# Two graph attention layers around a graph convolution, then a perceptron

A Trainium2 kernel in raw Bass, and a series of changes to it. Each change is traced through the code, then its result is given.

The kernel runs a graph network over 2048 rows as a sequence of blocks, each with one instruction stream per engine and explicit semaphores. Most blocks walk T = 16 row tiles through `staged_tiles`, which issues each stage with a lag and alternates two buffers by tile parity. In `build_attention`, ScalarE writes steps into `mask[b]`, VectorE takes the minimum with `adj_t`, and TensorE multiplies the masks with the split values that Pool prepares in `parts[u]`. VectorE then evacuates each chunk's sums into `hidden`. Counting semaphores such as `masks_used`, `parts_step` and `evac_step` order the producers and readers of each buffer, and `settle` adds an increment of `passed` after some waits.

## The inputs

The reference program's inputs, by name, type and shape:

~~~text
x: float32 [2048, 512]
adj: float32 [2048, 2048]
L0_gnn_W_seq: float32 [512, 512]
L0_gnn_a1: float32 [32]
L0_gnn_a2: float32 [32]
L0_gnn_W_out: float32 [512, 512]
L0_gnn_b_out: float32 [512]
L1_gnn_W: float32 [512, 512]
L1_gnn_b: float32 [512]
L3_gnn_W: float32 [8, 512, 64]
L3_gnn_a1: float32 [8, 64]
L3_gnn_a2: float32 [8, 64]
L3_gnn_W1: float32 [256, 512]
L3_gnn_b1: float32 [256]
L3_gnn_W2: float32 [128, 256]
L3_gnn_b2: float32 [128]
L3_gnn_W3: float32 [256, 128]
L3_gnn_b3: float32 [256]
L3_gnn_W4: float32 [512, 256]
L3_gnn_b4: float32 [512]
~~~

## The kernel

This version passes the check below. Parts that the changes do not touch are left out, as marked.

~~~python
from contextlib import ExitStack
import concourse.bass as bass
from concourse import mybir
F32 = mybir.dt.float32
BF16 = mybir.dt.bfloat16
F16 = mybir.dt.float16
ALU = mybir.AluOpType
ACT = mybir.ActivationFunctionType
AX_X = mybir.AxisListType.X
P = 128
N = 2048
T = N // P
D = 512
KT = D // P
EPS = 1e-5
SLOPE = 0.2
LO_SCALE = float(2**11)
STEP_SCALE = float(2**60)
JB = 4
NB = T // JB
RING = 4
def later(t, than=1):
    return not isinstance(t, int) or t > than
def col(x, t):
    return x[:, bass.ds(t, 1)]
def staged_tiles(eng, *stages):
    lags = [lag for lag, _ in stages]
    head = (max(lags) + 3) // 2 * 2
    tail = T + min(lags) - min(lags) % 2
    def step(base, q, checked):
        for lag, emit in stages:
            par = (q - lag) % 2
            pair = base + (q - lag - par) // 2
            if not checked or 0 <= 2 * pair + par < T:
                emit(2 * pair + par, pair, par)
    for s in range(head):
        step(s // 2, s % 2, True)
    with eng.Fori(head // 2, tail // 2) as i:
        for q in range(2):
            step(i, q, False)
    for s in range(tail, T + max(lags)):
        step(s // 2, s % 2, True)
class Mem:
    def __init__(self, nc, stack, prefix):
        self.nc, self.stack, self.prefix = nc, stack, prefix
    def sb(self, name, shape, dt=F32):
        return self.stack.enter_context(self.nc.sbuf_tensor(f"{self.prefix}_{name}", shape, dt))
    def ps(self, name, shape, dt=F32):
        return self.stack.enter_context(self.nc.psum_tensor(f"{self.prefix}_{name}", shape, dt))
    def sem(self, name):
        return self.stack.enter_context(self.nc.semaphore(f"{self.prefix}_{name}"))
class LayerNorm:
# ... lines 53 to 67 left out
    def vector(self, dve, x, t, par):
        nc = self.nc
        nc.vector.bn_stats(self.stats[par][:], x).then_inc(self.stats_done, 1)
        dve.wait_ge(self.stats_done, t + 1)
        self.consts["settle"](dve)
        nc.vector.bn_aggr(self.mean_var[par][:], self.stats[par][:]).then_inc(self.moments_done, 1)
        dve.wait_ge(self.moments_done, t + 1)
# ... lines 75 to 77 left out
    def pool(self, pool, t, par):
# ... lines 79 to 83 left out
        last = self.rstd[par]
        if self.row_factor is not None:
            nc.gpsimd.tensor_tensor(self.scale[par][:], self.rstd[par][:], col(self.row_factor, t),
                                    ALU.mult).then_inc(self.scale_done, 1)
# ... lines 88 to 95 left out
def load_tiles(sp, src, dst, loaded, used, used_lead=2):
    def load(t, pair, par):
        sp.dma_start(dst[par][:], src[t]).then_inc(loaded[par], 16)
    for par in range(2):
        load(par, 0, par)
    with sp.Fori(1, T // 2) as pair:
        for par in range(2):
            sp.wait_ge(used, 2 * pair + par - 1)
            load(2 * pair + par, pair, par)
def rows(x):
    return x.rearrange("(t p) d -> t p d", p=P)
def build_constants(nc, consts):
    with ExitStack() as stack:
        m = Mem(nc, stack, "const")
        filled = m.sem("filled")
        with nc.Block() as block:
            @block.gpsimd
            def _(pool):
                nc.gpsimd.memset(consts["neg_half"][:], -0.5)
                nc.gpsimd.memset(consts["ones_bf16"][:], 1.0)
                nc.gpsimd.memset(consts["ident"][:], 0.0).then_inc(filled, 1)
                pool.wait_ge(filled, 1)
                nc.gpsimd.affine_select(out=consts["ident"][:], in_=consts["ident"][:],
                                        compare_op=ALU.not_equal, fill=1.0, base=0, pattern=[[-1, P]],
                                        channel_multiplier=1)
def build_projection(nc, name, consts, x_src, w_dram, a12_dram, heads, keep, s1_dram, spare):
    dh = D // heads
    with ExitStack() as stack:
        m = Mem(nc, stack, name)
        w = m.sb("w", [P, KT, D])
        a12 = m.sb("a12", [P, 2, D])
        wa_terms = spare[:, 0:KT * D].rearrange("p (k n) -> p k n", k=KT)
        wa = m.sb("wa", [P, KT, 2 * heads])
        x = [m.sb(f"x{p}", [P, D]) for p in range(2)]
        h = [m.sb(f"h{p}", [P, D]) for p in range(2)]
        ht = [m.sb(f"ht{p}", [P, KT, P]) for p in range(2)]
        s12 = m.sb("s12", [P, T, 2 * heads])
        clipped = m.sb("clipped", [P, T, 2, heads])
        s1_rows = spare[0:heads, KT * D:KT * D + N]
        ps_t = [m.ps(f"ps_t{p}", [P, KT, P]) for p in range(2)]
# ... lines 136 to 153 left out
        with nc.Block() as block:
            @block.sync
            def _(sp):
                sp.dma_start(w[:], w_dram.rearrange("(k p) n -> p k n", p=P)).then_inc(w_loaded, 16)
                sp.dma_start(a12[:], a12_dram.unsqueeze(0).broadcast_to([P, 2, D])).then_inc(w_loaded, 16)
                load_tiles(sp, rows(x_src), x, x_loaded, h_ready)
                sp.wait_ge(rows_out, T)
                sp.dma_start(s1_dram, s1_rows).then_inc(s1_stored, 16)
                sp.wait_ge(s1_stored, 16)
            @block.gpsimd
            def _(pool):
                nc.gpsimd.memset(values[:, :, :, dh:dh + 1], 1.0).then_inc(ones_set, 1)
                staged_tiles(pool, (0, lambda t, pair, par: ln.pool(pool, t, par)))
            @block.scalar
            def _(act):
# ... lines 169 to 175 left out
                def rows_copy(t, pair, par):
                    act.wait_ge(projected, t + 1)
                    nc.scalar.copy(s1_rows[:, bass.ts(t, P)], ps_r[par][0:heads, 0:P]).then_inc(rows_out, 1)
                staged_tiles(act, (0, normed), (1, transposed_out), (2, rows_copy))
                act.wait_ge(values_out, T + 2)
                nc.scalar.activation(exp_s2[:, :, :, 0], s12[:, :, heads:], ACT.Exp)
# ... lines 182 to 187 left out
            def _(dve):
# ... lines 189 to 197 left out
                for s in range(2):
# ... lines 199 to 203 left out
                    nc.vector.tensor_reduce(wa[:, :, s * heads:(s + 1) * heads],
                                            wa_terms.rearrange("p k (h d) -> p k h d", h=heads),
                                            AX_X, ALU.add).then_inc(wa_ready, 1)
                dve.sem_inc(values_out, 2)
                staged_tiles(dve, (0, stats), (2, out))
                dve.wait_ge(values_out, T + 2)
                nc.vector.tensor_scalar(clipped[:, :, 0, :], s12[:, :, 0:heads], 0.0, None, ALU.min)
# ... lines 211 to 213 left out
            def _(pe):
# ... lines 215 to 236 left out
                pe.wait_ge(wa_ready, 2)
                staged_tiles(pe, (0, turn), (1, project))
def build_lonely_rows(nc, consts, adj_t, adj_loaded, lonely):
    CH = 512
# ... lines 241 to 247 left out
            def _(pe):
                pe.wait_ge(adj_loaded, 16 * NB)
                for c in range(N // CH):
                    for j in range(T):
                        mm = nc.tensor.matmul(ps_deg[:, c, :], consts["ones_bf16"][:],
                                              adj_t[:, j, c * CH:(c + 1) * CH],
                                              start=(j == 0), stop=(j == T - 1))
                    mm.then_inc(counted, 1)
            @block.vector
            def _(dve):
                for c in range(N // CH):
                    cols = slice(c * CH, (c + 1) * CH)
                    dve.wait_ge(counted, c + 1)
                    nc.vector.tensor_scalar(lonely[:, cols], ps_deg[:, c, :], 0.0, None,
                                            ALU.is_equal).then_inc(flagged, 1)
                    dve.wait_ge(flagged, c + 1)
                    nc.vector.tensor_tensor(adj_t[:, :, cols], adj_t[:, :, cols],
                                            lonely[:, cols].unsqueeze(1).broadcast_to([P, T, CH]), ALU.add)
def build_attention(nc, name, settle, heads, keep, adj_t, s1_dram, ring, hidden, mean_rows=None):
# ... lines 267 to 269 left out
    IT = 2048 // region
    CW = IT * P
    NCH = N // CW
    NEVAC = 6 if mean_rows is None else 8
    with ExitStack() as stack:
        m = Mem(nc, stack, name)
        left = [ring[:, RING * JB * CW:].bitcast(F32) if RING * JB * CW < ring.shape[1] else None]
        def small(name, shape):
            size = 1
            for n in shape[1:]:
                size *= n
            if left[0] is None or size > left[0].shape[1]:
                return m.sb(name, shape)[:]
            at, left[0] = left[0][:, 0:size], left[0][:, size:]
# ... lines 284 to 289 left out
        JV = 4
# ... lines 291 to 300 left out
        masks_used = m.sem("masks_used")
        parts_step = m.sem("parts_step")
        parts_ready = m.sem("parts_ready")
        psum_free = m.sem("psum_free")
        evac_step = m.sem("evac_step")
        values, exp_s2, step_bias, row_exps = keep["values"], keep["exp_s2"], keep["step_bias"], keep["row_exps"]
        HC = 2 * NCH
        def head_pairs(eng, body):
            body(0, True)
            with eng.Fori(1, heads // 2) as pair:
                body(pair, False)
        with nc.Block() as block:
            @block.sync
            def _(sp):
                def body(pair, first):
                    for k in range(HC):
                        g = pair * HC + k
                        head, c = 2 * pair + k // NCH, k % NCH
                        if not first or k >= 2:
                            sp.wait_ge(steps_ready, NB * (g - 1))
                        sp.dma_start(s1_wide[k % 2][:],
                                     s1_dram[bass.ds(head, 1), c * CW:(c + 1) * CW].broadcast_to([P, CW])
                                     ).then_inc(s1_loaded[k % 2], 16)
                head_pairs(sp, body)
            @block.gpsimd
            def _(pool):
                NP = 5 * (T // JV)
                def body(pair, first):
                    for u in range(2):
                        head = 2 * pair + u
                        if not first:
                            pool.wait_ge(masks_used, NB * NCH * (head - 1))
                        for v in range(T // JV):
                            js = slice(v * JV, (v + 1) * JV)
                            base = NP * head + 5 * v
                            def part(n):
                                return parts[u][:, js, :].rearrange("p j (s n c) -> p j s n c", s=3, n=3)[:, :, 0::2, n, :]
                            if not first or u or v:
                                pool.wait_ge(parts_step, base)
                                settle(pool)
                            nc.gpsimd.tensor_tensor(
                                weighted[:],
                                values[:, js, head, :].unsqueeze(2).broadcast_to([P, JV, 2, c1]),
                                exp_s2[:, js, head, :].unsqueeze(3).broadcast_to([P, JV, 2, c1]),
                                ALU.mult).then_inc(parts_step, 1)
                            pool.wait_ge(parts_step, base + 1)
                            settle(pool)
                            nc.gpsimd.tensor_copy(part(0), weighted[:]).then_inc(parts_step, 1)
                            pool.wait_ge(parts_step, base + 2)
                            nc.gpsimd.tensor_tensor(rest[:], weighted[:], part(0), ALU.subtract).then_inc(parts_step, 1)
                            pool.wait_ge(parts_step, base + 3)
                            settle(pool)
                            nc.gpsimd.tensor_copy(part(1), rest[:]).then_inc(parts_step, 1)
                            pool.wait_ge(parts_step, base + 4)
                            nc.gpsimd.tensor_tensor(part(2), rest[:], part(1), ALU.subtract).then_inc(parts_step, 1)
                        pool.wait_ge(parts_step, NP * (head + 1))
                        settle(pool)
                        nc.gpsimd.tensor_scalar(parts[u][:, :, 3 * c1:6 * c1], parts[u][:, :, 6 * c1:9 * c1],
                                                -1.0, 1.0, ALU.mult, ALU.mult).then_inc(parts_ready, 1)
                head_pairs(pool, body)
            @block.scalar
            def _(act):
                def body(pair, first):
                    for k in range(HC):
                        head = 2 * pair + k // NCH
                        g = pair * HC + k
                        act.wait_ge(s1_loaded[k % 2], 16 * (pair * NCH + k // 2 + 1))
                        settle(act)
                        for b in range(NB):
                            if not first or k >= 1:
                                act.wait_ge(masks_used, NB * (g - 1) + b + 1)
                                settle(act)
                            for q in range(JB):
                                j = b * JB + q
                                op = nc.scalar.activation(mask[b][:, q, :], s1_wide[k % 2][:], ACT.Relu,
                                                          bias=step_bias[:, j, bass.ds(head, 1)],
                                                          scale=STEP_SCALE)
                            op.then_inc(steps_ready, 1)
                head_pairs(act, body)
            @block.vector
            def _(dve):
                def make_masks(pair, k, b):
                    c = k % NCH
                    g = pair * HC + k
                    dve.wait_ge(steps_ready, NB * g + b + 1)
                    nc.vector.tensor_tensor(mask[b], mask[b],
                                            adj_t[:, b * JB:(b + 1) * JB, c * CW:(c + 1) * CW],
                                            ALU.min).then_inc(masks_ready, 1)
                def evacuate(pair, k):
                    c = k % NCH
                    head = 2 * pair + k // NCH
                    g = pair * HC + k
                    its = slice(c * IT, (c + 1) * IT)
                    base = NEVAC * g
                    done = [0]
                    def link(op):
                        op.then_inc(evac_step, 1)
                        done[0] += 1
                        return base + done[0]
                    wide = [P, IT, c1]
                    if not isinstance(base, int) or base > 0:
                        dve.wait_ge(evac_step, base)
                    dve.wait_ge(masks_used, NB * (g + 1))
                    sums = ps[k % 2][:, :, 0:6 * c1].rearrange("p i (s n c) -> p i s c n", s=2, n=3)
                    link(nc.vector.tensor_reduce(sum_a[:], sums[:, :, 0], AX_X, ALU.add))
                    op = nc.vector.tensor_reduce(sum_b[:], sums[:, :, 1], AX_X, ALU.add)
                    op.then_inc(psum_free, 1)
                    dve.wait_ge(evac_step, base + 1)
                    link(nc.vector.tensor_tensor(sum_a[:], sum_a[:],
                                                 row_exps[:, its, 0, bass.ds(head, 1)].broadcast_to(wide), ALU.mult))
                    dve.wait_ge(psum_free, g + 3)
                    at = link(nc.vector.tensor_tensor(sum_b[:], sum_b[:],
                                                      row_exps[:, its, 1, bass.ds(head, 1)].broadcast_to(wide), ALU.mult))
                    dve.wait_ge(evac_step, at)
                    at = link(nc.vector.tensor_tensor(num_den[:], sum_a[:], sum_b[:], ALU.add))
                    if mean_rows is not None:
                        lonely_col, all_rows = mean_rows
                        dve.wait_ge(evac_step, at)
                        link(nc.vector.tensor_tensor(sum_a[:], lonely_col[:, its].unsqueeze(2).broadcast_to(wide),
                                                     all_rows[:, bass.ds(head, 1), :].broadcast_to(wide), ALU.mult))
                        dve.wait_ge(evac_step, at + 1)
                        at = link(nc.vector.tensor_tensor(num_den[:], num_den[:], sum_a[:], ALU.add))
                    dve.wait_ge(evac_step, at)
                    at = link(nc.vector.reciprocal(recip[:], num_den[:, :, dh:dh + 1]))
                    dve.wait_ge(evac_step, at)
                    at = link(nc.vector.tensor_tensor(hidden[:, its, bass.ds(head * dh, dh)], num_den[:, :, 0:dh],
                                                      recip[:].broadcast_to([P, IT, dh]), ALU.mult))
                    assert done[0] == NEVAC
                def body(pair, first):
                    for k in range(HC):
                        for b in range(NB):
                            make_masks(pair, k, b)
                            if b == 1 and k >= 1:
                                evacuate(pair, k - 1)
                            if b == 1 and k == 0 and not first:
                                evacuate(pair - 1, HC - 1)
                dve.sem_inc(psum_free, 2)
                head_pairs(dve, body)
                evacuate(heads // 2 - 1, HC - 1)
            @block.tensor
            def _(pe):
                def body(pair, first):
                    for k in range(HC):
                        g = pair * HC + k
# ... lines 445 to 482 left out
def build_attention_out(nc, consts, x_src, x_dst, hidden, w_dram, b_dram, h_parts, adj_t, lonely):
    with ExitStack() as stack:
# ... lines 485 to 505 left out
        y_ready = m.sem("y_ready")
        low_ready = m.sem("low_ready")
        exp_ready = m.sem("exp_ready")
        x_added = m.sem("x_added")
        x1_ready = m.sem("x1_ready")
        h_ready = m.sem("h_ready")
        with nc.Block() as block:
            @block.sync
            def _(sp):
                sp.dma_start(w[:], w_dram.rearrange("(k p) n -> p k n", p=P)).then_inc(w_loaded, 16)
                sp.dma_start(bias[:], b_dram.unsqueeze(0).broadcast_to([P, D])).then_inc(w_loaded, 16)
                load_tiles(sp, rows(x_src), x, x_loaded, x_added)
            @block.gpsimd
            def _(pool):
                def pick(t, pair, par):
                    if later(t):
                        pool.wait_ge(turned, t - 1)
                    consts["settle"](pool)
                    nc.gpsimd.tensor_copy(g[par][:], hidden[:, t, :]).then_inc(g_ready, 1)
                def store(t, pair, par):
                    pool.wait_ge(x1_ready, t + 1)
                    pool.dma_start(rows(x_dst)[t], x1[par][:]).then_inc(x1_stored[par], 16)
                staged_tiles(pool, (0, pick), (3, lambda t, pair, par: ln.pool(pool, t, par)), (3, store))
                for par in range(2):
                    pool.wait_ge(x1_stored[par], 16 * (T // 2))
            @block.tensor
            def _(pe):
                def turn(t, pair, par):
                    pe.wait_ge(g_ready, t + 1)
                    for k in range(KT):
                        mm = nc.tensor.transpose(ps_t[par][:, k, :], g[par][:, k * P:(k + 1) * P],
                                                 consts["ident"][:])
                    mm.then_inc(turned, 1)
                def project(t, pair, par):
                    pe.wait_ge(gt_ready, t + 1)
                    if later(t):
                        pe.wait_ge(y_ready, t - 1)
                    for k in range(KT):
                        mm = nc.tensor.matmul(ps_y[par][:], gt[par][:, k, :], w[:, k, :],
                                              start=(k == 0), stop=(k == KT - 1))
                    mm.then_inc(projected, 1)
                pe.wait_ge(w_loaded, 32)
                staged_tiles(pe, (0, turn), (1, project))
            @block.scalar
            def _(act):
                def turned_out(t, pair, par):
                    act.wait_ge(turned, t + 1)
                    nc.scalar.copy(gt[par][:], ps_t[par][:]).then_inc(gt_ready, 1)
                def exp_low(t, pair, par):
                    act.wait_ge(low_ready, t + 1)
                    nc.scalar.activation(low[par][:], low[par][:], ACT.Exp).then_inc(exp_ready, 1)
                def normed(t, pair, par):
                    if later(t):
                        act.wait_ge(split.rest_ready, t - 1)
                    ln.scalar(act, h[par][:], x1[par][:], t, par).then_inc(h_ready, 1)
                staged_tiles(act, (0, turned_out), (1, exp_low), (2, normed),
                             (3, lambda t, pair, par: split.scalar(act, t, par)))
            @block.vector
            def _(dve):
                def biased(t, pair, par):
                    dve.wait_ge(projected, t + 1)
                    nc.vector.tensor_tensor(y[par][:], ps_y[par][:], bias[:], ALU.add).then_inc(y_ready, 1)
                    dve.wait_ge(y_ready, t + 1)
                    nc.vector.tensor_scalar(low[par][:], y[par][:], 0.0, None, ALU.min).then_inc(low_ready, 1)
                    dve.wait_ge(x_loaded[par], 16 * (pair + 1))
                    dve.wait_ge(low_ready, t + 1)
                    nc.vector.scalar_tensor_tensor(out=y[par][:], in0=y[par][:], scalar=0.0, in1=x[par][:],
                                                   op0=ALU.max, op1=ALU.add).then_inc(x_added, 1)
                def residual(t, pair, par):
                    dve.wait_ge(exp_ready, t + 1)
                    dve.wait_ge(x_added, t + 1)
                    if later(t):
                        dve.wait_ge(x1_stored[par], 16 * pair)
                        dve.wait_ge(h_ready, t - 1)
                    nc.vector.scalar_tensor_tensor(out=x1[par][:], in0=low[par][:], scalar=-1.0, in1=y[par][:],
                                                   op0=ALU.add, op1=ALU.add).then_inc(x1_ready, 1)
                    dve.wait_ge(x1_ready, t + 1)
                    ln.vector(dve, x1[par][:], t, par)
                def halves(t, pair, par):
                    dve.wait_ge(h_ready, t + 1)
                    if later(t):
                        dve.wait_ge(split.done, t - 1)
                    split.vector(dve, h[par][:], t, par)
                def restore(t, pair, par):
                    nc.vector.tensor_tensor(adj_t[:, t, :], adj_t[:, t, :], lonely[:], ALU.subtract)
                dve.wait_ge(w_loaded, 32)
                staged_tiles(dve, (0, biased), (1, residual), (2, halves), (2, restore))
class AdjacencyProduct:
    def __init__(self, nc, m, matrix, parts):
# ... lines 595 to 611 left out
    def scalar(self, act, t, par, scale=1.0 / LO_SCALE):
        act.wait_ge(self.summed, t + 1)
        if later(t):
            act.wait_ge(self.joined, t - 1)
        if isinstance(scale, float):
            op = self.nc.scalar.mul(self.lo_scaled[par][:], self.lo[par][:], scale)
        else:
# ... lines 619 to 625 left out
def build_linear_layer(nc, consts, x_src, x_dst, wt_dram, b_dram, adj_dram, adj_t, h_parts, sym, stats, adj_copy):
    with ExitStack() as stack:
# ... lines 628 to 651 left out
        with nc.Block() as block:
            @block.sync
            def _(sp):
                sp.dma_start(w[:], wt_dram.rearrange("(k p) n -> p k n", p=P)).then_inc(w_loaded, 16)
                sp.dma_start(bias[:], b_dram.unsqueeze(0).broadcast_to([P, D])).then_inc(w_loaded, 16)
                load_tiles(sp, rows(x_src), x, x_loaded, x2_ready)
            @block.gpsimd
            def _(pool):
                def fetch(t, pair, par):
                    if later(t, 0):
                        pool.wait_ge(adj_counted, t)
                        pool.wait_ge(sym_ready, t)
                    pool.dma_start(adj_rows[:], rows(adj_dram)[t]).then_inc(adj_loaded, 16)
                def store(t, pair, par):
                    pool.wait_ge(x2_ready, t + 1)
                    pool.dma_start(rows(x_dst)[t], x2[par][:]).then_inc(x2_stored[par], 16)
                staged_tiles(pool, (0, fetch), (2, store))
                for par in range(2):
                    pool.wait_ge(x2_stored[par], 16 * (T // 2))
                pool.wait_ge(deg_step, 1)
                nc.gpsimd.tensor_tensor(stats["dinv"][:], stats["deg"][:],
                                        consts["neg_half"][:, 0:1].broadcast_to([P, T]), ALU.pow)\
                    .then_inc(deg_step, 1)
            @block.tensor
            def _(pe):
# ... lines 677 to 690 left out
                pe.wait_ge(w_loaded, 32)
                staged_tiles(pe, (0, lambda t, pair, par: prod.tensor(pe, t, par, range(0, T // 2))), (1, turn),
                             (0, lambda t, pair, par: prod.tensor(pe, t, par, range(T // 2, T))), (1, project))
            @block.scalar
            def _(act):
                def turned_out(t, pair, par):
                    act.wait_ge(turned, t + 1)
                    nc.scalar.copy(aggt[par][:], ps_t[par][:]).then_inc(aggt_ready, 1)
                def count(t, pair, par):
                    act.wait_ge(adj_loaded, 16 * (t + 1))
                    nc.scalar.activation(adj_copy[:], adj_rows[:], ACT.Copy,
                                         accum_out=col(stats["neighbours"], t)).then_inc(adj_counted, 1)
                staged_tiles(act, (1, turned_out), (0, lambda t, pair, par: prod.scalar(act, t, par)), (0, count))
            @block.vector
            def _(dve):
# ... lines 706 to 729 left out
                dve.wait_ge(w_loaded, 32)
                staged_tiles(dve, (0, symmetric), (0, join), (1, out))
                dve.wait_ge(sym_ready, T)
                nc.vector.tensor_scalar(stats["deg"][:], stats["deg2"][:], 0.5, 1.0, ALU.mult,
# ... lines 734 to 750 left out
            def _(sp):
                load_tiles(sp, rows(x_src), x, x_loaded, h_ready)
            @block.gpsimd
            def _(pool):
                staged_tiles(pool, (0, lambda t, pair, par: ln.pool(pool, t, par)))
            @block.scalar
            def _(act):
                def normed(t, pair, par):
                    if later(t):
                        act.wait_ge(split.rest_ready, t - 1)
                    ln.scalar(act, h[par][:], x[par][:], t, par).then_inc(h_ready, 1)
                staged_tiles(act, (0, normed), (1, lambda t, pair, par: split.scalar(act, t, par)))
            @block.vector
            def _(dve):
                def stats_of(t, pair, par):
                    dve.wait_ge(x_loaded[par], 16 * (pair + 1))
                    ln.vector(dve, x[par][:], t, par)
                def halves(t, pair, par):
                    dve.wait_ge(h_ready, t + 1)
                    if later(t):
                        dve.wait_ge(split.done, t - 1)
                    split.vector(dve, h[par][:], t, par)
                staged_tiles(dve, (0, stats_of), (1, halves))
# ... lines 774 to 784 left out
            def _(pe):
                staged_tiles(pe, (0, lambda t, pair, par: prod.tensor(pe, t, par, range(T))))
            @block.scalar
            def _(act):
                def low(t, pair, par):
                    prod.scalar(act, t, par, col(stats["lo_half_dinv"], t))
                def lo_part(t, pair, par):
                    act.wait_ge(rest_ready, t + 1)
                    nc.scalar.mul(z_parts[:, t, 1, :], split_rest[:], LO_SCALE).then_inc(lo_done, 1)
                staged_tiles(act, (0, low), (0, lo_part))
            @block.vector
            def _(dve):
                def join(t, pair, par):
                    if later(t, 0):
                        dve.wait_ge(rest_ready, t)
                    prod.vector(dve, z[:], t, par, col(stats["half_dinv"], t))
                    dve.wait_ge(prod.joined, t + 1)
                    nc.vector.tensor_copy(z_parts[:, t, 0, :], z[:]).then_inc(hi_done, 1)
                    dve.wait_ge(hi_done, t + 1)
                    if later(t, 0):
                        dve.wait_ge(lo_done, t)
                    nc.vector.tensor_tensor(split_rest[:], z[:], z_parts[:, t, 0, :],
                                            ALU.subtract).then_inc(rest_ready, 1)
                staged_tiles(dve, (0, join))
def build_second_product(nc, x_src, x_dst, adj_t, z_parts, spare):
    with ExitStack() as stack:
# ... lines 811 to 818 left out
        with nc.Block() as block:
            @block.sync
            def _(sp):
                load_tiles(sp, rows(x_src), x, x_loaded, x3_ready)
            @block.gpsimd
            def _(pool):
                def store(t, pair, par):
                    pool.wait_ge(x3_ready, t + 1)
                    pool.dma_start(rows(x_dst)[t], x3[par][:]).then_inc(x3_stored[par], 16)
                staged_tiles(pool, (0, store))
                for par in range(2):
                    pool.wait_ge(x3_stored[par], 16 * (T // 2))
            @block.tensor
            def _(pe):
                staged_tiles(pe, (0, lambda t, pair, par: prod.tensor(pe, t, par, range(T))))
            @block.scalar
            def _(act):
                staged_tiles(act, (0, lambda t, pair, par: prod.scalar(act, t, par)))
            @block.vector
            def _(dve):
                def residual(t, pair, par):
                    if later(t, 0):
                        dve.wait_ge(x3_ready, t)
                    prod.vector(dve, y[par][:], t, par)
                    dve.wait_ge(prod.joined, t + 1)
                    dve.wait_ge(x_loaded[par], 16 * (pair + 1))
                    if later(t):
                        dve.wait_ge(x3_stored[par], 16 * pair)
                    nc.vector.tensor_tensor(x3[par][:], y[par][:], x[par][:], ALU.add).then_inc(x3_ready, 1)
                staged_tiles(dve, (0, residual))
def build_value_sums(nc, heads, values, all_rows):
    c1 = D // heads + 1
# ... lines 851 to 859 left out
            def _(pe):
                pe.wait_ge(ones_set, 1)
                for s in range(2):
                    for t in range(T):
                        mm = nc.tensor.matmul(ps[s][:, 0:half * c1], ones[:],
                                              values[:, t, s * half:(s + 1) * half, :].rearrange("p h c -> p (h c)"),
                                              start=(t == 0), stop=(t == T - 1))
                mm.then_inc(summed, 1)
            @block.vector
            def _(dve):
                nc.vector.memset(ones[:], 1.0).then_inc(ones_set, 1)
                dve.wait_ge(summed, 1)
                for s in range(2):
                    nc.vector.tensor_copy(all_rows[:, s * half:(s + 1) * half, :].rearrange("p h c -> p (h c)"),
                                          ps[s][:, 0:half * c1])
def build_perceptron(nc, consts, x_src, out, hidden, layers):
    (w1_dram, b1_dram), (w2_dram, b2_dram), (w3_dram, b3_dram), (w4_dram, b4_dram) = layers
    with ExitStack() as stack:
# ... lines 878 to 904 left out
        stored = [m.sem(f"stored{p}") for p in range(2)]
        low_ready = m.sem("low_ready")
        high_ready = m.sem("high_ready")
        exp_ready = m.sem("exp_ready")
# ... lines 909 to 915 left out
        with nc.Block() as block:
            @block.sync
            def _(sp):
                for w, dram in ((w1, w1_dram), (w2, w2_dram), (w3, w3_dram), (w4, w4_dram)):
                    sp.dma_start(w[:], dram.rearrange("(k p) n -> p k n", p=P)).then_inc(w_loaded, 16)
                for b, dram in ((b1, b1_dram), (b2, b2_dram), (b3, b3_dram)):
                    sp.dma_start(b[:], dram).then_inc(w_loaded, 16)
                sp.dma_start(b4[:], b4_dram.unsqueeze(0).broadcast_to([P, D])).then_inc(w_loaded, 16)
                load_tiles(sp, rows(x_src), x, x_loaded, xb_ready)
            @block.gpsimd
            def _(pool):
                def biased(t, pair, par):
                    pool.wait_ge(x_loaded[par], 16 * (pair + 1))
                    if later(t):
                        pool.wait_ge(y_ready, t - 1)
                    nc.gpsimd.tensor_tensor(xb[par][:], x[par][:], b4[:], ALU.add).then_inc(xb_ready, 1)
                def store(t, pair, par):
                    pool.wait_ge(y_ready, t + 1)
                    pool.dma_start(rows(out)[t], y[par][:]).then_inc(stored[par], 16)
                pool.wait_ge(w_loaded, 16 * 8)
                staged_tiles(pool, (0, biased), (2, store))
                for par in range(2):
                    pool.wait_ge(stored[par], 16 * (T // 2))
            @block.tensor
            def _(pe):
# ... lines 941 to 946 left out
                def layer(n, ps, w, src, src_ready, kts, mts, free, lag_free):
                    def emit(t, pair, par):
                        pe.wait_ge(src_ready, t + 1)
                        if later(t, lag_free - 1):
                            pe.wait_ge(free, t + 1 - lag_free)
                        o = ps[par] if isinstance(ps, list) else ps
                        for mt in range(mts):
                            for k in range(kts):
# ... lines 955 to 966 left out
                pe.wait_ge(w_loaded, 16 * 8)
                staged_tiles(pe, (0, turn), (4, last),
                             (3, layer(3, ps_3, w3, o2, relu_ready[1], M2, M3, relu_ready[2], 1)),
                             (2, layer(2, ps_2, w2, o1, relu_ready[0], M1, M2, relu_ready[1], 1)),
                             (1, layer(1, ps_1, w1, enct, enct_ready, KT, M1, relu_ready[0], 2)))
            @block.scalar
            def _(act):
                def exps(t, pair, par):
                    act.wait_ge(low_ready, t + 1)
                    nc.scalar.activation(low[par][:], low[par][:], ACT.Exp).then_inc(exp_ready, 1)
                def turned_out(t, pair, par):
                    act.wait_ge(turned, t + 1)
                    nc.scalar.copy(enct[par][:], ps_t[par][:]).then_inc(enct_ready, 1)
                def relu(n, ps, dst, b, mts):
                    def emit(t, pair, par):
                        act.wait_ge(summed[n - 1], t + 1)
                        o = ps[par] if isinstance(ps, list) else ps
                        for mt in range(mts):
                            op = nc.scalar.activation(dst[par][:, mt, :], o[:, mt * P:(mt + 1) * P], ACT.Relu,
                                                      bias=b[:, mt:mt + 1])
                        op.then_inc(relu_ready[n - 1], 1)
                    return emit
                act.wait_ge(w_loaded, 16 * 8)
                staged_tiles(act, (1, turned_out), (4, relu(3, ps_3, o3, b3, M3)), (3, relu(2, ps_2, o2, b2, M2)),
                             (2, relu(1, ps_1, o1, b1, M1)), (0, exps))
            @block.vector
            def _(dve):
                def parts_of(t, pair, par):
                    if later(t):
                        dve.wait_ge(enc_ready, t - 1)
                    nc.vector.tensor_scalar(low[par][:], hidden[:, t, :], 0.0, None, ALU.min).then_inc(low_ready, 1)
                    nc.vector.tensor_scalar(high[par][:], hidden[:, t, :], 0.0, None, ALU.max).then_inc(high_ready, 1)
                def encode(t, pair, par):
                    dve.wait_ge(exp_ready, t + 1)
                    dve.wait_ge(high_ready, t + 1)
                    if later(t):
                        dve.wait_ge(turned, t - 1)
                    nc.vector.scalar_tensor_tensor(out=enc[par][:], in0=low[par][:], scalar=-1.0, in1=high[par][:],
                                                   op0=ALU.add, op1=ALU.add).then_inc(enc_ready, 1)
                def final(t, pair, par):
                    dve.wait_ge(summed[3], t + 1)
                    dve.wait_ge(xb_ready, t + 1)
                    if later(t):
                        dve.wait_ge(stored[par], 16 * pair)
                    nc.vector.tensor_tensor(y[par][:], ps_4[par][:], xb[par][:], ALU.add).then_inc(y_ready, 1)
                staged_tiles(dve, (0, parts_of), (1, encode), (5, final))
def build(nc, a, out):
    x1 = nc.dram_tensor("after_l0", (N, D), F32, kind="Internal").ap()
    x2 = nc.dram_tensor("after_l1", (N, D), F32, kind="Internal").ap()
    x3 = nc.dram_tensor("after_l2", (N, D), F32, kind="Internal").ap()
    def attention_memory(stack, prefix, heads):
        m = Mem(nc, stack, prefix)
        return {"values": m.sb("values", [P, T, heads, D // heads + 1]),
                "exp_s2": m.sb("exp_s2", [P, T, heads, 2]),
                "step_bias": m.sb("step_bias", [P, T, heads]),
                "row_exps": m.sb("row_exps", [P, T, 2, heads])}
    with ExitStack() as stack:
        m = Mem(nc, stack, "all")
        consts = {"neg_half": m.sb("neg_half", [P, 1]), "ident": m.sb("ident", [P, P]),
                  "ones_bf16": m.sb("ones_bf16", [P, P], BF16)}
        passed = m.sem("wait_passed")
        consts["settle"] = lambda eng: eng.sem_inc(passed, 1)
        stats = {n: m.sb(n, [P, T]) for n in ("deg2", "deg", "dinv", "half_dinv", "lo_half_dinv", "neighbours",
                                              "lonely")}
        adj_t = m.sb("adj_t", [P, T, N], BF16)
        sym = m.sb("sym_or_hidden", [P, T, N], BF16)
        flat = sym[:].rearrange("p t n -> p (t n)")
        hidden = flat[:, 0:T * N // 2].bitcast(F32).rearrange("p (t d) -> p t d", t=T)
        ring = flat[:, T * N // 2:T * N]
        spare = ring.bitcast(F32)
        adj_loaded = m.sem("adj_t_loaded")
        with nc.Block() as block:
            @block.gpsimd
            def _(pool):
                for b in range(NB):
                    pool.dma_start(adj_t[:, b * JB:(b + 1) * JB, :],
                                   a["adj_t"][b * JB * P:(b + 1) * JB * P, :].rearrange("(j p) n -> p j n", p=P))\
                        .then_inc(adj_loaded, 16)
        build_constants(nc, consts)
        wide = m.sb("lonely_wide", [P, N], BF16)
        with ExitStack() as att:
            keep = attention_memory(att, "keep0", 16)
            s1 = nc.dram_tensor("s1_rows0", (16, N), F32, kind="Internal").ap()
            build_projection(nc, "proj0", consts, a["x"], a["w0"], a["a0"], 16, keep, s1, spare)
            build_lonely_rows(nc, consts, adj_t, adj_loaded, wide)
            build_attention(nc, "att0", consts["settle"], 16, keep, adj_t, s1, ring, hidden)
        with ExitStack() as layers:
            h_parts = Mem(nc, layers, "gcn").sb("h_parts", [P, T, 2, D], F16)
# ... lines 1055 to 1060 left out
        with ExitStack() as att:
            keep = attention_memory(att, "keep3", 8)
            all_rows = Mem(nc, att, "gat3").sb("all_rows", [P, 8, D // 8 + 1])
            s1 = nc.dram_tensor("s1_rows3", (8, N), F32, kind="Internal").ap()
            build_projection(nc, "proj3", consts, x3, a["w3"], a["a3"], 8, keep, s1, spare)
            build_value_sums(nc, 8, keep["values"], all_rows)
            build_attention(nc, "att3", consts["settle"], 8, keep, adj_t, s1, ring, hidden, (stats["lonely"], all_rows))
        build_perceptron(nc, consts, x3, out, hidden,
                         [(a[f"mlp_w{n}_t"], a[f"mlp_b{n}"]) for n in range(1, 5)])
def kernel(**inputs):
# ... lines 1071 to 1074 left out
    laid = {
        "x": i["x"], "adj": i["adj"], "adj_t": i["adj"].T,
        "w0": i["L0_gnn_W_seq"],
        "a0": np.stack([np.tile(i["L0_gnn_a1"], 16), np.tile(i["L0_gnn_a2"], 16)]),
# ... lines 1079 to 1089 left out
    aps = {k: nc.dram_tensor(f"in_{k}", arrays[f"in_{k}"].shape, F32, kind="ExternalInput").ap() for k in laid}
    out = nc.dram_tensor("out_0_dram", (N, D), F32, kind="ExternalOutput").ap()
# ... lines 1092 to 1094 left out
~~~

## The check

Each version is built for the chip and then run in the instruction-level simulator with its race detector on. The run must end, and the outputs must be finite and agree with the reference within bounds. A version can fail by a data race (a PSUM bank conflict among them), a semaphore race, a deadlock, NaN or inf, wrong values, a read of memory that it has not written, or a refusal by the build. The simulator fills memory that was never written with NaN and refuses most reads of bytes that still belong to an earlier tile.

## Change 1, to the kernel above

~~~diff
--- before.py
+++ after.py
@@ -108,6 +108,7 @@
     with ExitStack() as stack:
         m = Mem(nc, stack, "const")
         filled = m.sem("filled")
+        settled = consts["settled"]
         with nc.Block() as block:
             @block.gpsimd
             def _(pool):
@@ -117,7 +118,7 @@
                 pool.wait_ge(filled, 1)
                 nc.gpsimd.affine_select(out=consts["ident"][:], in_=consts["ident"][:],
                                         compare_op=ALU.not_equal, fill=1.0, base=0, pattern=[[-1, P]],
-                                        channel_multiplier=1)
+                                        channel_multiplier=1).then_inc(settled, 1)
 def build_projection(nc, name, consts, x_src, w_dram, a12_dram, heads, keep, s1_dram, spare):
     dh = D // heads
     with ExitStack() as stack:
@@ -1009,7 +1010,7 @@
                     if later(t):
                         dve.wait_ge(stored[par], 16 * pair)
                     nc.vector.tensor_tensor(y[par][:], ps_4[par][:], xb[par][:], ALU.add).then_inc(y_ready, 1)
-                staged_tiles(dve, (0, parts_of), (1, encode), (5, final))
+                staged_tiles(dve, (0, parts_of), (1, encode), (4, final))
 def build(nc, a, out):
     x1 = nc.dram_tensor("after_l0", (N, D), F32, kind="Internal").ap()
     x2 = nc.dram_tensor("after_l1", (N, D), F32, kind="Internal").ap()
@@ -1024,8 +1025,8 @@
         m = Mem(nc, stack, "all")
         consts = {"neg_half": m.sb("neg_half", [P, 1]), "ident": m.sb("ident", [P, P]),
                   "ones_bf16": m.sb("ones_bf16", [P, P], BF16)}
-        passed = m.sem("wait_passed")
-        consts["settle"] = lambda eng: eng.sem_inc(passed, 1)
+        consts["settled"] = m.sem("constants_settled")
+        consts["settle"] = lambda eng: eng.wait_ge(consts["settled"], 1)
         stats = {n: m.sb(n, [P, T]) for n in ("deg2", "deg", "dinv", "half_dinv", "lo_half_dinv", "neighbours",
                                               "lonely")}
         adj_t = m.sb("adj_t", [P, T, N], BF16)
~~~

`settle` becomes a wait for `settled` to reach 1, which the `affine_select` in `build_constants` now increments, and the perceptron's `final` moves from lag 5 to lag 4. Two things are to be checked: whether `settled` reaches 1 without depending on an engine that waits in `settle`, and whether the `summed[3]` count that `final` awaits is reachable from `encode` calls VectorE has already issued.

`settled` is incremented by the `affine_select` in `build_constants`. Ahead of it on Pool stand four `adj_t` loads, three memsets and `pool.wait_ge(filled, 1)`, which the third memset satisfies. None of them calls `settle`, so the count reaches 1 and the later `settle` waits pass.

In step `s`, `staged_tiles` gives a stage of lag `l` tile `s - l`, in the listed order. VectorE's step 4 is `parts_of` of tile 4, `encode` of tile 3 and `final` of tile 0; `encode` of tile 4 belongs to step 5. TensorE lists `(0, turn), (4, last)`, so its step 4 begins with `turn` of tile 4, then `last` of tile 0.

`final` of tile 0 waits for `summed[3]` to reach 1, the sum in `ps_4` that `last` forms. `last` stands behind `turn` of tile 4, the reader of `enc` that `encode` guards with `dve.wait_ge(turned, t - 1)`, and that needs a fifth `encode`. Four have been issued; the fifth stands behind `final`. VectorE and TensorE wait for each other.

Verdict: it deadlocks.

Result: the version deadlocked.

~~~text
DeadlockException: Deadlock detected!
simulate(): machine quiescent with 29 timeline(s) still parked — deadlock:
  core 0 I-10515: parked on SemWait { wait: SyncWait { sync_type: semaphore, id: 250, ant_name: Some("mlp_xb_ready"), wait_mode: sem_ge_reg, wait_value: None, wait_reg: Some("SP_tmp_9507") }, receive_overhead_ns: 0 }
  core 0 I-9534: parked on SemWait { wait: SyncWait { sync_type: semaphore, id: 251, ant_name: Some("mlp_y_ready"), wait_mode: sem_ge_imm, wait_value: Some(1), wait_reg: None }, receive_overhead_ns: 35 }
  core 0 I-9536: parked on DeviceAcquire { device: Engine { engine: Pool, component: WAIT_STAGE }, role: OTHER, parts: DeviceParts { mask: 65535, mode: 0 } }
  core 0 I-9651: parked on DeviceAcquire { device: Engine { engine: PE, component: WAIT_STAGE }, role: OTHER, parts: DeviceParts { mask: 65535, mode: 0 } }
[cut]
~~~

## Change 2, to the kernel above

~~~diff
--- before.py
+++ after.py
@@ -354,7 +354,6 @@
                             pool.wait_ge(parts_step, base + 4)
                             nc.gpsimd.tensor_tensor(part(2), rest[:], part(1), ALU.subtract).then_inc(parts_step, 1)
                         pool.wait_ge(parts_step, NP * (head + 1))
-                        settle(pool)
                         nc.gpsimd.tensor_scalar(parts[u][:, :, 3 * c1:6 * c1], parts[u][:, :, 6 * c1:9 * c1],
                                                 -1.0, 1.0, ALU.mult, ALU.mult).then_inc(parts_ready, 1)
                 head_pairs(pool, body)
@@ -365,11 +364,9 @@
                         head = 2 * pair + k // NCH
                         g = pair * HC + k
                         act.wait_ge(s1_loaded[k % 2], 16 * (pair * NCH + k // 2 + 1))
-                        settle(act)
                         for b in range(NB):
                             if not first or k >= 1:
                                 act.wait_ge(masks_used, NB * (g - 1) + b + 1)
-                                settle(act)
                             for q in range(JB):
                                 j = b * JB + q
                                 op = nc.scalar.activation(mask[b][:, q, :], s1_wide[k % 2][:], ACT.Relu,
@@ -398,8 +395,6 @@
                         done[0] += 1
                         return base + done[0]
                     wide = [P, IT, c1]
-                    if not isinstance(base, int) or base > 0:
-                        dve.wait_ge(evac_step, base)
                     dve.wait_ge(masks_used, NB * (g + 1))
                     sums = ps[k % 2][:, :, 0:6 * c1].rearrange("p i (s n c) -> p i s c n", s=2, n=3)
                     link(nc.vector.tensor_reduce(sum_a[:], sums[:, :, 0], AX_X, ALU.add))
~~~

In `build_attention`, the change removes Pool's `settle` before the negating `tensor_scalar`, both ScalarE `settle` calls, and the `evac_step` wait on `base` opening `evacuate`. Two things are to be checked: whether `sum_a`, `num_den` and `recip` are rewritten only after the preceding evacuation's accesses finish, and whether each Relu into `mask[b]` still follows both the load of `s1_wide` and the release by `masks_used`.

An evacuation makes `NEVAC` increments of `evac_step`, 6 or 8, starting from `base`. The last reader of `sum_a` is an add into `num_den`, and the reciprocal is issued only behind a `dve.wait_ge(evac_step, at)` that counts it, so the next `tensor_reduce` overwrites nothing still being read. The closing multiply reads `num_den` and `recip` and is increment `NEVAC`. The next evacuation waits for `base + 1` after one link of its own. Exactly `base + 1` increments have been issued, so that multiply is complete before `num_den` or `recip` is written.

On ScalarE, `16 * (pair * NCH + k // 2 + 1)` is the full count for this load, since each pair makes `HC = 2 * NCH` loads, `NCH` per parity. SP refills a buffer only after `NB * (g - 1)` steps, so one load per semaphore is in flight. The wait for `NB * (g - 1) + b + 1` still releases `mask[b]` from chunk `g - 1`. The deleted `settle` calls only incremented `passed`. Pool's negation still follows `NP * (head + 1)`, all 20 steps of each head.

Verdict: it passes the check.

Result: the version passed the check.

## Change 3, to the kernel above

~~~diff
--- before.py
+++ after.py
@@ -520,7 +520,6 @@
                 def pick(t, pair, par):
                     if later(t):
                         pool.wait_ge(turned, t - 1)
-                    consts["settle"](pool)
                     nc.gpsimd.tensor_copy(g[par][:], hidden[:, t, :]).then_inc(g_ready, 1)
                 def store(t, pair, par):
                     pool.wait_ge(x1_ready, t + 1)
@@ -568,7 +567,6 @@
                     dve.wait_ge(y_ready, t + 1)
                     nc.vector.tensor_scalar(low[par][:], y[par][:], 0.0, None, ALU.min).then_inc(low_ready, 1)
                     dve.wait_ge(x_loaded[par], 16 * (pair + 1))
-                    dve.wait_ge(low_ready, t + 1)
                     nc.vector.scalar_tensor_tensor(out=y[par][:], in0=y[par][:], scalar=0.0, in1=x[par][:],
                                                    op0=ALU.max, op1=ALU.add).then_inc(x_added, 1)
                 def residual(t, pair, par):
~~~

In `build_attention_out`, `pick` no longer calls `settle` before its copy, and `biased` no longer waits on `low_ready` before the in-place update of `y[par]`. Two things are to be checked: whether `g[par]` is overwritten only after the transposes of its earlier tile have read it, and whether the write to `y[par]` is ordered after the `tensor_scalar` that reads `y[par]` into `low[par]`.

`turn` increments `turned` once per tile, on the last of its four transposes. From tile 2 on, `pick` waits for `t - 1`, which covers tiles 0 to `t - 2`, and `t - 2` last used `g[par]`. The Trainium skill, "TensorE: Matmul & The Clock Gate", states that matmuls complete in program order, so this increment covers all four. The deleted `settle` only incremented `passed`; the wait stays ahead of the copy.

`dve.wait_ge(y_ready, t + 1)` still completes the add into `y[par]` before either reader. `tensor_scalar` reads `y[par]` and writes `low[par]`, which the next instruction does not touch. The `scalar_tensor_tensor` is in place: `in0=y[par][:]` and `out=y[par][:]` have one pattern. VectorE takes its instructions strictly in order, so `tensor_scalar` starts first. The Trainium skill, "VectorE: DVE Perf Modes", leaves two-tensor ops no 2-port mode, so the update runs as one ascending stream, and the single-source `tensor_scalar` reads at least as fast. Each element is therefore written after this instruction's own read of it, and that read follows `tensor_scalar`'s, even if the update starts before `tensor_scalar` has drained. ScalarE still takes `low[par]` behind `low_ready`.

Verdict: it passes the check.

Result: the version passed the check.
